# A change to a kernel

A Trainium2 kernel in raw Bass. Each change is traced through the code before it is run; then its result is given, and at the end why.

## The inputs

From the reference program:

~~~python
kernel_name = 'mk_dlrm_tower_d1_rec_r8_0af57e'
~~~

The reference program's inputs, by name, type and shape:

~~~text
r_bottom_mlp_out: float32 [2048, 128]
ids: int32 [2048, 27]
tbl_0: float32 [1000, 128]
tbl_1: float32 [12500, 128]
tbl_2: float32 [1250, 128]
tbl_3: float32 [125000, 128]
tbl_4: float32 [1000, 128]
tbl_5: float32 [12500, 128]
tbl_6: float32 [1250, 128]
tbl_7: float32 [1250, 128]
tbl_8: float32 [1000, 128]
tbl_9: float32 [12500, 128]
tbl_10: float32 [12500, 128]
tbl_11: float32 [12500, 128]
tbl_12: float32 [1000, 128]
tbl_13: float32 [1250, 128]
tbl_14: float32 [1000, 128]
tbl_15: float32 [1000, 128]
tbl_16: float32 [12500, 128]
tbl_17: float32 [12500, 128]
tbl_18: float32 [1250, 128]
tbl_19: float32 [12500, 128]
tbl_20: float32 [1250, 128]
tbl_21: float32 [1250, 128]
tbl_22: float32 [1250, 128]
tbl_23: float32 [1000, 128]
tbl_24: float32 [1250, 128]
tbl_25: float32 [1250, 128]
tbl_26: float32 [1000, 128]
W_top1: float32 [607, 512]
b_top1: float32 [512]
W_top2: float32 [512, 256]
b_top2: float32 [256]
W_top3: float32 [256, 1]
~~~

## The kernel

This version passes the check below.

~~~python
import concourse.bass as bass
from concourse import mybir
from contextlib import ExitStack
B = 2048
F = 27
D = 128
VOCAB = [1000, 12500, 1250, 125000, 1000, 12500, 1250, 1250, 1000, 12500, 12500, 12500, 1000, 1250,
         1000, 1000, 12500, 12500, 1250, 12500, 1250, 1250, 1250, 1000, 1250, 1250, 1000]
N1, N2 = 512, 256
PAIRS = F * (F - 1) // 2
ROWS = 125
SMALLEST = [f for f in range(F) if VOCAB[f] == 8 * ROWS]
NEXT = [f for f in range(F) if VOCAB[f] == 10 * ROWS]
HOT_TABLES = SMALLEST[:4] + NEXT[:1] + SMALLEST[4:6] + NEXT[1:2] + SMALLEST[6:]
HOT = len(HOT_TABLES)
GATHERED_TABLES = [f for f in range(F) if f not in HOT_TABLES]
GATHERED = len(GATHERED_TABLES)
ORDER = HOT_TABLES + GATHERED_TABLES
CHUNKS = [VOCAB[f] // ROWS for f in HOT_TABLES]
HALF = 128
HALVES = B // HALF
TILE = 2 * HALF
WINDOW = 4
WIDE = WINDOW * HALF
OWN = [[(0, 1)], [(2, 3), (4,)], [(5, 6), (7,)], [(8, 9)]]
PARTS = 2
MASKS = 5
SLOTS = 2
STAGES = 3
PAD = 32
PACK = 2
GRAM_ROWS = (PACK - 1) * PAD + F - 1
COLUMNS = 64
STRIPS = 128 // COLUMNS
STRIP = 16
SET = STRIPS * STRIP
SETS = HALF // SET
X_CHUNKS = 3
WEIGHT_LOADS = 6 + X_CHUNKS
SPLIT = 112
Y_COLUMNS = 32
Y_STRIPS = 128 // Y_COLUMNS
def spread(count, most):
    n = -(-count // most)
    sizes = [count // n + (i < count % n) for i in range(n)]
    return [(sum(sizes[:i]), size) for i, size in enumerate(sizes)]
GROUPS = spread(GATHERED, 4)
NG = len(GROUPS)
RING = 2 * NG
BLOCKS = [(F - X_CHUNKS - 3 * r, F - 1 - 3 * r) for r in range(-(-(F - 1) // X_CHUNKS))]
BLOCK_ROW = [sum(n for _, n in BLOCKS[:r]) for r in range(len(BLOCKS))]
X_ROWS = [sum(n for i, n in BLOCKS if i + c > 0) for c in range(X_CHUNKS)]
assert max(X_ROWS) <= 128
LAST = HALVES - 1
TILES = HALVES // 2
UNITS = TILES + 1
BANKS = 3
def used(n, b):
    return (n - b + BANKS - 1) // BANKS
LOOKUPS = [(ks, 0, m + 1) for m in range(WINDOW) for ks in OWN[m] if len(ks) == 2]
FRONT = len(LOOKUPS)
AFTER = []
for h in range(LAST):
    AFTER.append([len(LOOKUPS) + i for i in range(len(OWN[h % WINDOW]))])
    LOOKUPS += [(ks, h + 1, min(WINDOW, LAST - h)) for ks in OWN[h % WINDOW]]
ENTRIES = [CHUNKS[ks[0]] * len(ks) // 2 for ks, _, _ in LOOKUPS]
def entries_to(n):
    return sum(ENTRIES[:n])
def owner(entry):
    return max(n for n in range(len(LOOKUPS)) if entries_to(n) <= entry)
def lookup_fills(n):
    return [("lookup", n, k) for k in LOOKUPS[n][0]]
LATE = {ks[0]: m for m in range(WINDOW) for ks in OWN[m] if len(ks) == 1}
SPLITS = [k for k in range(HOT) if k not in LATE] + list(LATE)
EXTRA = [[k for k, m in LATE.items() if h <= m] for h in range(max(LATE.values()) + 1)]
EXTRA_IDS = [(h, k) for h, ks in enumerate(EXTRA) for k in ks]
def groups_of(h):
    return range(NG + (h < len(EXTRA)))
FRONT_ORDER = [("lookup", 0), ("lookup", 1), ("transpose", 0, 0), ("transpose", 0, 1), ("lookup", 2),
               ("transpose", 0, 2), ("transpose", 0, 3), ("transpose", 0, 4), ("transpose", 0, 5), ("lookup", 3)]
assert FRONT == 4 and NG == 5
FILLS = []
for what in FRONT_ORDER:
    FILLS += lookup_fills(what[1]) if what[0] == "lookup" else [what]
FRONT_FILLS = len(FILLS)
for h in range(HALVES):
    if h > 0:
        FILLS += [("transpose", h, g) for g in groups_of(h)]
    if h < LAST:
        for n in AFTER[h]:
            FILLS += lookup_fills(n)
NUMBER = {what: n for n, what in enumerate(FILLS)}
def transpose_fill(h, g):
    return NUMBER["transpose", h, g]
def lookup_fill(n, k):
    return NUMBER["lookup", n, k]
def on_scalar(fill):
    return fill < FRONT_FILLS or fill % 2 == 1
def unit_columns(u):
    if u < TILES - 1:
        return u % 2, 0, TILE
    return (TILES - 1) % 2, (u - TILES + 1) * HALF, HALF
def build(nc, tables, idx_d, hot_ids_d, bottom_d, w1_d, wa_d, wb_d, b1_d, w2_d, b2_d, w3_d, ident_d, rowid_d, out_d):
    fp32, i32 = mybir.dt.float32, mybir.dt.int32
    f32r = mybir.dt.float32r
    ALU = mybir.AluOpType
    ACT = mybir.ActivationFunctionType
    ctx = ExitStack()
    with ctx:
        def sb(name, shape, dt):
            return ctx.enter_context(nc.sbuf_tensor(name, shape, dt))
        def ps(name, shape):
            return ctx.enter_context(nc.psum_tensor(name, shape, fp32))
        def sem(name):
            return ctx.enter_context(nc.semaphore(name))
        idx = sb("idx", [128, HALVES * GATHERED + len(EXTRA_IDS)], i32)
        rows = sb("rows", [128, 2, GATHERED * D], fp32)
        eT = sb("eT", [128, HALF, PAD], fp32)
        eH = sb("eH", [128, HOT, WIDE], fp32)
        pairs = sb("pairs", [128, (F - 1) * HALF], fp32)
        x = sb("x", [128, 2, 2, X_CHUNKS * HALF], fp32)
        bottom = sb("bottom", [128, 2, TILE], fp32)
        parts = [sb(f"parts{k}", [128, PARTS, CHUNKS[k] * D], f32r) for k in range(HOT)]
        mask = sb("mask", [128, MASKS, 2 * WIDE], f32r)
        hot_i = sb("hot_i", [128, SLOTS, 2 * WIDE], i32)
        rowid = sb("rowid", [128, 8 + 10], fp32)
        ident = sb("ident", [128, 128], fp32)
        w1 = sb("w1", [128, X_CHUNKS + 1, N1], fp32)
        w2 = sb("w2", [128, N1 // 128, N2], fp32)
        w3 = sb("w3", [128, N2 // 128, Y_COLUMNS], fp32)
        b1 = sb("b1", [128, N1 // 128], fp32)
        b2 = sb("b2", [128, N2 // 128], fp32)
        h1 = sb("h1", [128, N1 // 128, TILE], fp32)
        wb = h1[:, 0:N1 // TILE, :].rearrange("p m s -> p (m s)")
        h2 = sb("h2", [128, N2 // 128, TILE], fp32)
        y = sb("y", [128, TILE // Y_STRIPS], fp32)
        col_bank = [ps(f"col_bank{b}", [128, 512]) for b in range(BANKS)]
        gram_bank = [ps(f"gram_bank{b}", [128, STRIP // PACK, 32 * PACK]) for b in range(BANKS)]
        mlp_bank = [ps(f"mlp_bank{b}", [128, 2, TILE]) for b in range(2)]
        extra_gathered = [sem(f"extra_gathered{h}") for h in range(len(EXTRA))]
        idx_loaded = sem("idx_loaded")
        gathered = [sem(f"gathered{s}") for s in range(RING)]
        rowid_loaded = sem("rowid_loaded")
        ident_loaded = sem("ident_loaded")
        weights_loaded = sem("weights_loaded")
        w1_summed = sem("w1_summed")
        pads_cleared = sem("pads_cleared")
        table_loaded = [sem(f"table_loaded{s}") for s in range(STAGES)]
        high_made = sem("high_made")
        low_made = sem("low_made")
        hot_ids_loaded = [sem(f"hot_ids_loaded{s}") for s in range(SLOTS)]
        masks_made = sem("masks_made")
        masks_used = sem("masks_used")
        col_full = [sem(f"col_full{b}") for b in range(BANKS)]
        col_copied = [sem(f"col_copied{b}") for b in range(BANKS)]
        hot_copied = sem("hot_copied")
        gram_full = [sem(f"gram_full{b}") for b in range(BANKS)]
        gram_copied = [sem(f"gram_copied{b}") for b in range(BANKS)]
        x_loaded = [sem(f"x_loaded{p}") for p in range(2)]
        last_x_loaded = sem("last_x_loaded")
        bottom_loaded = [sem(f"bottom_loaded{p}") for p in range(2)]
        l1_full = sem("l1_full")
        h1_made = sem("h1_made")
        l2_full = sem("l2_full")
        h2_made = sem("h2_made")
        l3_full = sem("l3_full")
        y_made = sem("y_made")
        y_stored = sem("y_stored")
        def rows_of(h, g):
            first, size = GROUPS[g]
            return rows[:, h % 2, first * D:(first + size) * D]
        def stage_of(k):
            at = SPLITS.index(k) % STAGES * 8 * D
            return pairs[:, at:at + CHUNKS[k] * D]
        def extra_row(h, k):
            at = (h % 2 * len(LATE) + list(LATE).index(k)) * D
            return h1[:, 2:4, :].rearrange("p m s -> p (m s)")[:, at:at + D]
        def row_of(k, c):
            at = c if CHUNKS[k] == 8 else 8 + c
            return rowid[0:ROWS, at:at + 1]
        def gathered_count(h, g):
            n = h * NG + g
            return 16 * sum(GROUPS[k % NG][1] for k in range(n % RING, n + 1, RING))
        def transposed(h, g):
            n = transpose_fill(h, g)
            if g == NG:
                ks = EXTRA[h]
                step = ks[1] - ks[0] if len(ks) == 2 else 1
                return eT[:, :, ks[0]:ks[-1] + 1:step], \
                    col_bank[n % BANKS][:, 0:len(ks) * HALF].rearrange("p (f s) -> p s f", s=HALF)
            return eT[:, :, HOT + GROUPS[g][0]:HOT + GROUPS[g][0] + GROUPS[g][1]], \
                col_bank[n % BANKS][:, 0:GROUPS[g][1] * HALF].rearrange("p (f s) -> p s f", s=HALF)
        def looked_up(n, k):
            _, _, wide = LOOKUPS[n]
            first = (WINDOW - wide) * HALF if n < FRONT else 0
            return eH[:, k, first:first + wide * HALF], col_bank[lookup_fill(n, k) % BANKS][:, 0:wide * HALF]
        def pairs_of(s, t, j):
            a = s * SET + t * STRIP
            return pairs[0:F - 1, :].rearrange("p (g s) -> p g s", s=HALF)[:, :, a + j:a + STRIP:PACK]
        def gram_of(b, t, j):
            row = COLUMNS * t + PAD * j
            return gram_bank[b][row:row + F - 1, :, j * (F - 1):(j + 1) * (F - 1)].rearrange("p q g -> p g q")
        def x_block(h, r):
            (i, n), row = BLOCKS[r], BLOCK_ROW[r]
            c = max(0, 1 - i)
            return x[row:row + n, h // 2 % 2, h % 2, c * HALF:X_CHUNKS * HALF], \
                pairs[0:n, (i + c - 1) * HALF:(i + X_CHUNKS - 1) * HALF]
        def layer1_out(u, m):
            if u == TILES:
                return (*col_bank, gram_bank[1].rearrange("p q g -> p (q g)"))[m][:, 0:HALF]
            _, at, size = unit_columns(u)
            return mlp_bank[m // 2][:, m % 2, at:at + size]
        def layer2_out(u, m):
            if u == TILES:
                return gram_bank[2].rearrange("p q g -> p (q g)")[:, m * HALF:(m + 1) * HALF]
            _, at, size = unit_columns(u)
            return mlp_bank[0][:, m, at:at + size]
        def layer3_out(u):
            _, _, size = unit_columns(u)
            if u == TILES:
                return gram_bank[0].rearrange("p q g -> p (q g)")[:, 0:size // Y_STRIPS]
            return mlp_bank[1][:, 0, 0:size // Y_STRIPS]
        block = ctx.enter_context(nc.Block())
        @block.gpsimd
        def _(pool):
            pool.wait_ge(idx_loaded, 16)
            for h in range(HALVES):
                for g, (first, size) in enumerate(GROUPS):
                    before = h * NG + g - RING
                    if before >= 0:
                        n = transpose_fill(before // NG, before % NG)
                        pool.wait_ge(col_full[n % BANKS], n // BANKS + 1)
                    if h >= 2 and g == 0:
                        last = (h - 1) * SETS - 1
                        pool.wait_ge(gram_full[last % BANKS], last // BANKS + 1)
                    for i in range(size):
                        f = first + i
                        pool.indirect_dma_start(
                            out=rows_of(h, g)[:, i * D:(i + 1) * D], out_offset=None, in_=tables[GATHERED_TABLES[f]],
                            in_offset=bass.IndirectOffsetOnAxis(ap=idx[:, h * GATHERED + f:h * GATHERED + f + 1], axis=0),
                        ).then_inc(gathered[(h * NG + g) % RING], 16)
                if h < len(EXTRA):
                    if h >= 2:
                        n = transpose_fill(h - 2, NG)
                        pool.wait_ge(col_full[n % BANKS], n // BANKS + 1)
                    for k in EXTRA[h]:
                        at = HALVES * GATHERED + EXTRA_IDS.index((h, k))
                        pool.indirect_dma_start(
                            out=extra_row(h, k), out_offset=None, in_=tables[HOT_TABLES[k]],
                            in_offset=bass.IndirectOffsetOnAxis(ap=idx[:, at:at + 1], axis=0),
                        ).then_inc(extra_gathered[h], 16)
            for b in range(BANKS):
                pool.wait_ge(gram_copied[b], STRIPS * used(HALVES * SETS, b))
            for r in range(2, len(BLOCKS), 3):
                out, src = x_block(LAST, r)
                pool.dma_start(out, src).then_inc(last_x_loaded, 16)
        @block.sync
        def _(sp):
            def load_table(k):
                src = tables[HOT_TABLES[k]].rearrange("(p c) d -> p (c d)", c=CHUNKS[k])
                for a, b in ((0, SPLIT), (SPLIT, ROWS)):
                    sp.dma_start(stage_of(k)[a:b, :], src[a:b, :]).then_inc(table_loaded[SPLITS.index(k) % STAGES], 16)
            def load_hot_ids(n):
                ks, _, wide = LOOKUPS[n]
                size = len(ks) * wide * HALF
                if n >= SLOTS:
                    sp.wait_ge(masks_made, entries_to(n - SLOTS + 1))
                src = hot_ids_d[n:n + 1, 0:size]
                sp.dma_start(hot_i[:, n % SLOTS, 0:size], src.broadcast_to([128, size])).then_inc(hot_ids_loaded[n % SLOTS], 16)
            def load_bottom(t):
                if t >= 2:
                    sp.wait_ge(l1_full, 2 * (t - 1))
                sp.dma_start(bottom[:, t % 2, :], bottom_d[:, t * TILE:(t + 1) * TILE]).then_inc(bottom_loaded[t % 2], 16)
            def load_x(h, blocks):
                for b in range(BANKS):
                    sp.wait_ge(gram_copied[b], STRIPS * used((h + 1) * SETS, b))
                for r in blocks:
                    out, src = x_block(h, r)
                    sp.dma_start(out, src).then_inc(x_loaded[h % 2], 16)
            def store_y(t):
                sp.wait_ge(y_made, UNITS if t == TILES - 1 else t + 1)
                parts_of_y = 2 if t == TILES - 1 else 1
                out = out_d[:, t * TILE:(t + 1) * TILE].rearrange("a (h c s) -> c (a h) s", h=parts_of_y, c=Y_STRIPS)
                src = y[0:128:Y_COLUMNS, :].rearrange("c (h s) -> c h s", h=parts_of_y)
                sp.dma_start(out, src).then_inc(y_stored, 16)
            sp.dma_start(idx[:, :], idx_d).then_inc(idx_loaded, 16)
            load_table(SPLITS[0])
            load_hot_ids(0)
            sp.dma_start(rowid[:, :], rowid_d).then_inc(rowid_loaded, 16)
            load_table(SPLITS[1])
            load_table(SPLITS[2])
            load_hot_ids(1)
            sp.dma_start(ident[:, :], ident_d).then_inc(ident_loaded, 16)
            for i in range(STAGES, HOT):
                sp.wait_ge(low_made, i - 1 if i == HOT - 1 else i - STAGES + 1)
                load_table(SPLITS[i])
                if i in (4, 6):
                    load_hot_ids(i // 2)
            load_hot_ids(FRONT)
            sp.dma_start(w1[:, X_CHUNKS, :], wa_d).then_inc(weights_loaded, 16)
            sp.dma_start(wb, wb_d).then_inc(weights_loaded, 16)
            for c in range(X_CHUNKS):
                sp.dma_start(w1[0:X_ROWS[c], c, :], w1_d[0:X_ROWS[c], c * N1:(c + 1) * N1]).then_inc(weights_loaded, 16)
            sp.dma_start(w2[:, :, :], w2_d.rearrange("(c p) n -> p c n", p=128)).then_inc(weights_loaded, 16)
            sp.dma_start(w3[:, :, :].rearrange("p c m -> p (c m)"), w3_d).then_inc(weights_loaded, 16)
            sp.dma_start(b1[:, :], b1_d).then_inc(weights_loaded, 16)
            sp.dma_start(b2[:, :], b2_d).then_inc(weights_loaded, 16)
            for n in range(FRONT + 1, AFTER[1][0] + 1):
                load_hot_ids(n)
            for h in range(HALVES):
                if h % 2 == 0:
                    load_bottom(h // 2)
                    if h >= 4:
                        store_y(h // 2 - 2)
                load_x(h, range(0, len(BLOCKS), 3) if h == LAST else range(len(BLOCKS)))
                if h + 1 < LAST:
                    for n in AFTER[h + 1][1:] + (AFTER[h + 2][:1] if h + 2 < LAST else []):
                        load_hot_ids(n)
            store_y(TILES - 2)
            store_y(TILES - 1)
            sp.wait_ge(y_stored, 16 * TILES)
        @block.scalar
        def _(act):
            def make_high(k):
                i = SPLITS.index(k)
                act.wait_ge(table_loaded[i % STAGES], 32 * (i // STAGES) + 32)
                nc.scalar.activation(parts[k][0:ROWS, 0, :], stage_of(k)[0:ROWS, :], ACT.Copy).then_inc(high_made, 1)
            def copy_lookup(n):
                for k in LOOKUPS[n][0]:
                    fill = lookup_fill(n, k)
                    if on_scalar(fill):
                        act.wait_ge(col_full[fill % BANKS], fill // BANKS + 1)
                        out, src = looked_up(n, k)
                        nc.scalar.activation(out, src, ACT.Copy).then_inc(col_copied[fill % BANKS], 1)
            def copy_transposed(h, g):
                fill = transpose_fill(h, g)
                if on_scalar(fill):
                    act.wait_ge(col_full[fill % BANKS], fill // BANKS + 1)
                    out, src = transposed(h, g)
                    nc.scalar.activation(out, src, ACT.Copy).then_inc(col_copied[fill % BANKS], 1)
            def place_hot(h, m):
                ks = [k for k in sum(OWN[m], ()) if h >= len(EXTRA) or k not in EXTRA[h]]
                at, first, last = (h - m - 1) % WINDOW * HALF, ks[0], ks[-1] + 1
                return nc.scalar.activation(eT[:, :, first:last].rearrange("p s f -> p f s"),
                                            eH[:, first:last, at:at + HALF], ACT.Copy)
            def place_early(h):
                for b in range(BANKS):
                    act.wait_ge(gram_full[b], used(h * SETS, b))
                for m in range(WINDOW):
                    if m != (h - 1) % WINDOW:
                        place_hot(h, m)
            def place_late(h):
                for n in AFTER[h - 1]:
                    for k in LOOKUPS[n][0]:
                        fill = lookup_fill(n, k)
                        act.wait_ge(col_copied[fill % BANKS], fill // BANKS + 1)
                place_hot(h, (h - 1) % WINDOW).then_inc(hot_copied, 1)
            def copy_pairs(h):
                if h > 0:
                    act.wait_ge(x_loaded[(h - 1) % 2], 16 * len(BLOCKS) * ((h - 1) // 2 + 1))
                else:
                    act.wait_ge(low_made, HOT)
                for s in range(SETS):
                    n = h * SETS + s
                    act.wait_ge(gram_full[n % BANKS], n // BANKS + 1)
                    for j in range(PACK):
                        last = nc.scalar.activation(pairs_of(s, 1, j), gram_of(n % BANKS, 1, j), ACT.Copy)
                    last.then_inc(gram_copied[n % BANKS], 1)
            def relu1(u, b):
                _, at, size = unit_columns(u)
                act.wait_ge(l1_full, 2 * u + b + 1)
                if u == 0 and b == 0:
                    act.wait_ge(w1_summed, 1)
                for m in range(2 * b, 2 * b + 2):
                    last = nc.scalar.activation(h1[:, m, at:at + size], layer1_out(u, m), ACT.Relu, bias=b1[:, m:m + 1])
                last.then_inc(h1_made, 1)
            def relu2(u):
                _, at, size = unit_columns(u)
                act.wait_ge(l2_full, u + 1)
                for m in range(2):
                    last = nc.scalar.activation(h2[:, m, at:at + size], layer2_out(u, m), ACT.Relu, bias=b2[:, m:m + 1])
                last.then_inc(h2_made, 1)
            def copy_y(u):
                _, at, size = unit_columns(u)
                act.wait_ge(l3_full, u + 1)
                if u > 0:
                    act.wait_ge(y_stored, 16 * min(u, TILES - 1))
                nc.scalar.activation(y[:, at // Y_STRIPS:(at + size) // Y_STRIPS], layer3_out(u), ACT.Copy).then_inc(y_made, 1)
            for k in SPLITS[0:3]:
                make_high(k)
            copy_lookup(0)
            for k in SPLITS[3:6]:
                make_high(k)
            copy_lookup(1)
            copy_transposed(0, 0)
            copy_transposed(0, 1)
            for k in SPLITS[6:8]:
                make_high(k)
            copy_lookup(2)
            for g in (2, 3, 4, 5):
                copy_transposed(0, g)
            for k in LATE:
                make_high(k)
            for m in range(WINDOW):
                for n in [n for n in range(FRONT) if LOOKUPS[n][0] in OWN[m]]:
                    if n == FRONT - 1:
                        copy_lookup(n)
                    for k in LOOKUPS[n][0]:
                        fill = lookup_fill(n, k)
                        act.wait_ge(col_copied[fill % BANKS], fill // BANKS + 1)
                last = place_hot(0, m)
            last.then_inc(hot_copied, 1)
            copy_pairs(0)
            place_early(1)
            for n in AFTER[0]:
                copy_lookup(n)
            place_late(1)
            for h in range(1, HALVES):
                for g in groups_of(h):
                    copy_transposed(h, g)
                if h % 2 == 0 and h >= 4:
                    copy_y(h // 2 - 2)
                copy_pairs(h)
                if h % 2 == 0:
                    relu1(h // 2 - 1, 0)
                elif h >= 3:
                    relu2(h // 2 - 1)
                if h < LAST:
                    place_early(h + 1)
                    for n in AFTER[h]:
                        copy_lookup(n)
                    place_late(h + 1)
                if h % 2 == 0:
                    relu1(h // 2 - 1, 1)
            for b in range(BANKS):
                act.wait_ge(gram_copied[b], STRIPS * used(HALVES * SETS, b))
            for r in range(1, len(BLOCKS), 3):
                out, src = x_block(LAST, r)
                nc.scalar.dma_start(out, src).then_inc(x_loaded[LAST % 2], 16)
            copy_y(TILES - 2)
            relu1(TILES - 1, 0)
            relu1(TILES - 1, 1)
            relu2(TILES - 1)
            for m in range(N1 // 128):
                act.wait_ge(l1_full, 2 * TILES + m + 1)
                nc.scalar.activation(h1[:, m, HALF:TILE], layer1_out(TILES, m), ACT.Relu, bias=b1[:, m:m + 1])\
                    .then_inc(h1_made, 1)
            relu2(TILES)
            for u in range(TILES - 1, UNITS):
                copy_y(u)
        @block.vector
        def _(dve):
            nc.vector.memset(eT[:, :, F:PAD], 0.0).then_inc(pads_cleared, 1)
            def make_masks(n, part=slice(None)):
                ks, _, wide = LOOKUPS[n]
                size = wide * HALF
                dve.wait_ge(hot_ids_loaded[n % SLOTS], 16 * (n // SLOTS) + 16)
                for c in range(ENTRIES[n])[part]:
                    entry = entries_to(n) + c
                    if entry >= MASKS:
                        old = owner(entry - MASKS)
                        at = entry - MASKS - entries_to(old)
                        if at < ENTRIES[old] - 1:
                            dve.wait_ge(masks_used, entries_to(old) - old + at + 1)
                        else:
                            fill = lookup_fill(old, LOOKUPS[old][0][-1])
                            dve.wait_ge(col_full[fill % BANKS], fill // BANKS + 1)
                    ids = hot_i[0:ROWS, n % SLOTS, 0:len(ks) * size]
                    if len(ks) == 2:
                        last = nc.vector.tensor_scalar(mask[0:ROWS, entry % MASKS, 0:2 * size], ids, row_of(ks[0], c), None,
                                                       ALU.is_equal)
                    else:
                        for i in range(2):
                            last = nc.vector.tensor_scalar(mask[0:ROWS, entry % MASKS, i * size:(i + 1) * size], ids,
                                                           row_of(ks[0], 2 * c + i), None, ALU.is_equal)
                    last.then_inc(masks_made, 1)
                    dve.drain()
            def copy_lookup(n):
                for k in LOOKUPS[n][0]:
                    fill = lookup_fill(n, k)
                    if not on_scalar(fill):
                        dve.wait_ge(col_full[fill % BANKS], fill // BANKS + 1)
                        dve.wait_ge(hot_copied, LOOKUPS[n][1])
                        out, src = looked_up(n, k)
                        nc.vector.tensor_copy(out, src).then_inc(col_copied[fill % BANKS], 1)
            def copy_transposed(h, g):
                fill = transpose_fill(h, g)
                if not on_scalar(fill):
                    dve.wait_ge(col_full[fill % BANKS], fill // BANKS + 1)
                    out, src = transposed(h, g)
                    nc.vector.tensor_copy(out, src).then_inc(col_copied[fill % BANKS], 1)
            def copy_pairs(h):
                if h > 0:
                    dve.wait_ge(x_loaded[(h - 1) % 2], 16 * len(BLOCKS) * ((h - 1) // 2 + 1))
                for s in range(SETS):
                    n = h * SETS + s
                    dve.wait_ge(gram_full[n % BANKS], n // BANKS + 1)
                    for j in range(PACK):
                        last = nc.vector.tensor_copy(pairs_of(s, 0, j), gram_of(n % BANKS, 0, j))
                    last.then_inc(gram_copied[n % BANKS], 1)
            dve.wait_ge(rowid_loaded, 16)
            def make_low(k):
                dve.wait_ge(high_made, SPLITS.index(k) + 1)
                nc.vector.tensor_tensor(parts[k][0:ROWS, 1, :], stage_of(k)[0:ROWS, :],
                                        parts[k][0:ROWS, 0, :].bitcast(fp32), ALU.subtract).then_inc(low_made, 1)
            for n in range(FRONT):
                for k in LOOKUPS[n][0]:
                    make_low(k)
                make_masks(n)
            def make_entries(first, end):
                for n in range(FRONT, len(LOOKUPS)):
                    a, b = max(first, entries_to(n)), min(end, entries_to(n + 1))
                    if a < b:
                        make_masks(n, slice(a - entries_to(n), b - entries_to(n)))
            def masks_behind_gram(h):
                n = AFTER[h][0]
                pair_used = entries_to(n + 1) + MASKS
                make_entries(entries_to(n) + MASKS, pair_used)
                copy_lookup(n)
                for single in AFTER[h][1:]:
                    make_entries(pair_used, entries_to(single + 1) + MASKS)
                    copy_lookup(single)
            for k in LATE:
                make_low(k)
            ahead = entries_to(FRONT) + MASKS
            make_entries(entries_to(FRONT), ahead - 2)
            copy_pairs(0)
            make_entries(ahead - 2, ahead)
            masks_behind_gram(0)
            dve.wait_ge(weights_loaded, 16 * WEIGHT_LOADS)
            nc.vector.tensor_tensor(w1[:, X_CHUNKS, :], w1[:, X_CHUNKS, :], wb, ALU.add).then_inc(w1_summed, 1)
            for h in range(1, HALVES):
                for g in groups_of(h):
                    copy_transposed(h, g)
                copy_pairs(h)
                if h < LAST:
                    masks_behind_gram(h)
        @block.tensor
        def _(pe):
            def fill_free(fill):
                if fill >= BANKS:
                    pe.wait_ge(col_copied[fill % BANKS], fill // BANKS)
            def look_up(n):
                ks, _, wide = LOOKUPS[n]
                size, chunks = wide * HALF, CHUNKS[ks[0]]
                for k in ks:
                    fill_free(lookup_fill(n, k))
                    if n < FRONT or k in LATE and n == AFTER[LATE[k]][1]:
                        pe.wait_ge(low_made, SPLITS.index(k) + 1)
                for c in range(chunks):
                    entry = entries_to(n) + c * len(ks) // 2
                    if len(ks) == 2 or c % 2 == 0:
                        pe.wait_ge(masks_made, entry + 1)
                    for i, k in enumerate(ks):
                        fill = lookup_fill(n, k)
                        at = (i if len(ks) == 2 else c % 2) * size
                        for part in range(PARTS):
                            last = nc.tensor.matmul(
                                col_bank[fill % BANKS][:, 0:size], parts[k][0:ROWS, part, c * D:(c + 1) * D],
                                mask[0:ROWS, entry % MASKS, at:at + size], start=(c == 0 and part == 0),
                                stop=(c == chunks - 1 and part == PARTS - 1))
                        if c == chunks - 1:
                            last.then_inc(col_full[fill % BANKS], 1)
                    if c < chunks - 1 and (len(ks) == 2 or c % 2 == 1):
                        last.then_inc(masks_used, 1)
            def transpose(h, g):
                fill = transpose_fill(h, g)
                if g == NG:
                    pe.wait_ge(extra_gathered[h], 16 * len(EXTRA[h]))
                    sources = [extra_row(h, k) for k in EXTRA[h]]
                else:
                    pe.wait_ge(gathered[(h * NG + g) % RING], gathered_count(h, g))
                    sources = [rows_of(h, g)[:, i * D:(i + 1) * D] for i in range(GROUPS[g][1])]
                fill_free(fill)
                for i, src in enumerate(sources):
                    last = nc.tensor.transpose(col_bank[fill % BANKS][:, i * HALF:(i + 1) * HALF], src, ident[:, :])
                last.then_inc(col_full[fill % BANKS], 1)
            def multiply_pairs(h):
                for g in groups_of(h)[-3:]:
                    fill = transpose_fill(h, g)
                    pe.wait_ge(col_copied[fill % BANKS], fill // BANKS + 1)
                pe.wait_ge(hot_copied, h + 1)
                for s in range(SETS):
                    n = h * SETS + s
                    if n >= BANKS:
                        pe.wait_ge(gram_copied[n % BANKS], STRIPS * (n // BANKS))
                    for q in range(STRIP // PACK):
                        for t in range(STRIPS):
                            a = s * SET + t * STRIP + q * PACK
                            last = nc.tensor.matmul(
                                gram_bank[n % BANKS][COLUMNS * t:COLUMNS * t + GRAM_ROWS, q, 0:PACK * (F - 1)],
                                eT[:, a:a + PACK, :].rearrange("p s f -> p (s f)")[:, 0:GRAM_ROWS],
                                eT[:, a:a + PACK, 1:F], start=True, stop=True)
                    last.then_inc(gram_full[n % BANKS], 1)
            def layer1(u, blocks):
                buf, at, size = unit_columns(u)
                for m in blocks:
                    if m == 0:
                        for half in ((0, 1) if u < TILES - 1 else (0,)):
                            pe.wait_ge(x_loaded[half], 16 * len(BLOCKS) * (u + 1))
                        pe.wait_ge(bottom_loaded[buf], 16 * (u // 2 + 1))
                        if u > 0:
                            pe.wait_ge(h2_made, u)
                    if m == 2 and u > 0:
                        pe.wait_ge(y_made, u)
                    nc.tensor.matmul(layer1_out(u, m), w1[:, X_CHUNKS, m * 128:(m + 1) * 128], bottom[:, buf, at:at + size],
                                     start=True, stop=False)
                    for c in range(X_CHUNKS):
                        k = X_ROWS[c]
                        last = nc.tensor.matmul(layer1_out(u, m).rearrange("p (h s) -> p h s", s=HALF),
                                                w1[0:k, c, m * 128:(m + 1) * 128],
                                                x[0:k, buf, at // HALF:(at + size) // HALF, c * HALF:(c + 1) * HALF],
                                                start=False, stop=(c == X_CHUNKS - 1))
                    if m % 2 == 1:
                        last.then_inc(l1_full, 1)
            def last_layer1_bottom():
                pe.wait_ge(gram_copied[1], STRIPS * used(HALVES * SETS, 1))
                for m in range(N1 // 128):
                    nc.tensor.matmul(layer1_out(TILES, m), w1[:, X_CHUNKS, m * 128:(m + 1) * 128],
                                     bottom[:, (TILES - 1) % 2, HALF:TILE], start=True, stop=False)
            def last_layer1_pairs():
                direct = sum(1 for r in range(len(BLOCKS)) if r % 3 != 2)
                pe.wait_ge(x_loaded[LAST % 2], 16 * (len(BLOCKS) * (TILES - 1) + direct))
                pe.wait_ge(last_x_loaded, 16 * (len(BLOCKS) - direct))
                for m in range(N1 // 128):
                    for c in range(X_CHUNKS):
                        k = X_ROWS[c]
                        last = nc.tensor.matmul(layer1_out(TILES, m), w1[0:k, c, m * 128:(m + 1) * 128],
                                                x[0:k, (TILES - 1) % 2, 1, c * HALF:(c + 1) * HALF],
                                                start=False, stop=(c == X_CHUNKS - 1))
                    last.then_inc(l1_full, 1)
            def layer2(u):
                _, at, size = unit_columns(u)
                pe.wait_ge(h1_made, 2 * u + (2 if u < TILES else 4))
                for m in range(N2 // 128):
                    for c in range(N1 // 128):
                        last = nc.tensor.matmul(layer2_out(u, m), w2[:, c, m * 128:(m + 1) * 128],
                                                h1[:, c, at:at + size], start=(c == 0), stop=(c == N1 // 128 - 1))
                last.then_inc(l2_full, 1)
            def layer3(u):
                _, at, size = unit_columns(u)
                pe.wait_ge(h2_made, u + 1)
                part = size // Y_STRIPS
                for c in range(N2 // 128):
                    for t in range(Y_STRIPS):
                        last = nc.tensor.matmul(layer3_out(u)[t * Y_COLUMNS:(t + 1) * Y_COLUMNS, :], w3[:, c, :],
                                                h2[:, c, at + t * part:at + (t + 1) * part],
                                                start=(c == 0), stop=(c == N2 // 128 - 1))
                last.then_inc(l3_full, 1)
            for what, *which in FRONT_ORDER:
                if what == "lookup":
                    look_up(*which)
                else:
                    if which[1] == 0:
                        pe.wait_ge(ident_loaded, 16)
                    transpose(*which)
            pe.wait_ge(pads_cleared, 1)
            multiply_pairs(0)
            for n in AFTER[0]:
                look_up(n)
            for h in range(1, LAST):
                for g in groups_of(h):
                    transpose(h, g)
                if h % 2 == 0:
                    if h >= 4:
                        layer3(h // 2 - 2)
                    if h == 2:
                        pe.wait_ge(weights_loaded, 16 * WEIGHT_LOADS)
                        pe.wait_ge(w1_summed, 1)
                    layer1(h // 2 - 1, range(2))
                elif h >= 3:
                    layer2(h // 2 - 1)
                multiply_pairs(h)
                for n in AFTER[h]:
                    look_up(n)
                if h % 2 == 0:
                    layer1(h // 2 - 1, range(2, 4))
            for g in range(NG):
                transpose(LAST, g)
            layer2(TILES - 2)
            multiply_pairs(LAST)
            layer3(TILES - 2)
            layer1(TILES - 1, range(4))
            last_layer1_bottom()
            layer2(TILES - 1)
            last_layer1_pairs()
            layer2(TILES)
            layer3(TILES - 1)
            layer3(TILES)
def kernel(**inputs):
    import numpy as np
    import concourse.bacc as bacc
    from concourse.bass_utils import run_bass_kernel_spmd
    nc = bacc.Bacc("TRN2", target_bir_lowering=False, num_devices=1)
    arrays = {}
    def put(name, a):
        a = np.ascontiguousarray(a)
        arrays[name] = a
        return nc.dram_tensor(name, a.shape, mybir.dt.from_np(a.dtype), kind="ExternalInput").ap()
    ids = np.asarray(inputs["ids"])
    w_top1 = np.asarray(inputs["W_top1"])
    w1_pairs = np.zeros((max(X_ROWS), X_CHUNKS, N1), w_top1.dtype)
    for (first, n), row in zip(BLOCKS, BLOCK_ROW):
        for i in range(max(first, 1), first + X_CHUNKS):
            for j in range(i):
                a, b = max(ORDER[i], ORDER[j]), min(ORDER[i], ORDER[j])
                w1_pairs[row + j, i - first] = w_top1[D + a * (a - 1) // 2 + b]
    hot_ids = np.zeros((len(LOOKUPS), 2 * WIDE), ids.dtype)
    for n, (ks, first, wide) in enumerate(LOOKUPS):
        part = ids[first * HALF:(first + wide) * HALF, [HOT_TABLES[k] for k in ks]]
        hot_ids[n, 0:part.size] = part.T.reshape(-1)
    w_top3 = np.asarray(inputs["W_top3"])
    w3_padded = np.zeros((128, N2 // 128, Y_COLUMNS), w_top3.dtype)
    w3_padded[:, :, 0] = w_top3.reshape(N2 // 128, 128).T
    gather_ids = ids[:, GATHERED_TABLES].reshape(HALVES, HALF, GATHERED).transpose(1, 0, 2)
    extra_ids = [ids[h * HALF:(h + 1) * HALF, [HOT_TABLES[k]]] for h, k in EXTRA_IDS]
    row_ids = [np.arange(128 * c, dtype=np.float32).reshape(128, c) for c in (8, 10)]
    tables = [put(f"in_tbl_{f}", inputs[f"tbl_{f}"]) for f in range(F)]
    args = [
        put("in_gather_ids", np.concatenate([gather_ids.reshape(HALF, -1)] + extra_ids, axis=1)),
        put("in_hot_ids", hot_ids),
        put("in_bottom", np.asarray(inputs["r_bottom_mlp_out"]).T),
        put("in_w1_pairs", w1_pairs.reshape(-1, X_CHUNKS * N1)),
        put("in_w1_bottom_a", w_top1[0:D]),
        put("in_w1_bottom_b", w_top1[D + PAIRS:]),
        put("in_b1", np.asarray(inputs["b_top1"]).reshape(N1 // 128, 128).T),
        put("in_w2", inputs["W_top2"]),
        put("in_b2", np.asarray(inputs["b_top2"]).reshape(N2 // 128, 128).T),
        put("in_w3", w3_padded.reshape(128, -1)),
        put("in_identity", np.eye(128, dtype=np.float32)),
        put("in_row_of_chunk", np.concatenate(row_ids, axis=1)),
    ]
    out = nc.dram_tensor("out_y", (1, B), mybir.dt.float32, kind="ExternalOutput").ap()
    build(nc, tables, *args, out)
    r = run_bass_kernel_spmd(nc, [arrays], core_ids=[0])
    return r.results[0]["out_y"].reshape(B, 1)
~~~

## The check

Each version is built for the chip and then run in the instruction-level simulator with its race detector on. The run must end, and the outputs must be finite and agree with the reference within bounds. A version can fail by a data race, a semaphore race, a deadlock, NaN or inf, wrong values, a read of memory that it has not written, or a refusal by the build. The simulator fills memory that was never written with NaN and refuses most reads of bytes that still belong to an earlier tile.

## Change 1, to the kernel above

~~~diff
--- before.py
+++ after.py
@@ -217,8 +217,9 @@
             return mlp_bank[0][:, m, at:at + size]
         def layer3_out(u):
             _, _, size = unit_columns(u)
-            if u == TILES:
-                return gram_bank[0].rearrange("p q g -> p (q g)")[:, 0:size // Y_STRIPS]
+            if u >= TILES - 2:
+                first = {TILES - 2: 0, TILES - 1: TILE // Y_STRIPS, TILES: (TILE + HALF) // Y_STRIPS}[u]
+                return gram_bank[0].rearrange("p q g -> p (q g)")[:, first:first + size // Y_STRIPS]
             return mlp_bank[1][:, 0, 0:size // Y_STRIPS]
         block = ctx.enter_context(nc.Block())
         @block.gpsimd
@@ -310,14 +311,14 @@
             for h in range(HALVES):
                 if h % 2 == 0:
                     load_bottom(h // 2)
-                    if h >= 4:
-                        store_y(h // 2 - 2)
+                    if h >= 6:
+                        store_y(h // 2 - 3)
                 load_x(h, range(0, len(BLOCKS), 3) if h == LAST else range(len(BLOCKS)))
                 if h + 1 < LAST:
                     for n in AFTER[h + 1][1:] + (AFTER[h + 2][:1] if h + 2 < LAST else []):
                         load_hot_ids(n)
-            store_y(TILES - 2)
-            store_y(TILES - 1)
+            for t in range(TILES - 3, TILES):
+                store_y(t)
             sp.wait_ge(y_stored, 16 * TILES)
         @block.scalar
         def _(act):
@@ -368,7 +369,7 @@
                     last.then_inc(gram_copied[n % BANKS], 1)
             def relu1(u, b):
                 _, at, size = unit_columns(u)
-                act.wait_ge(l1_full, 2 * u + b + 1)
+                act.wait_ge(l1_full, 2 * u + (1 if b == 1 else 2))
                 if u == 0 and b == 0:
                     act.wait_ge(w1_summed, 1)
                 for m in range(2 * b, 2 * b + 2):
@@ -419,12 +420,12 @@
                 for g in groups_of(h):
                     copy_transposed(h, g)
                 if h % 2 == 0 and h >= 4:
+                    relu2(h // 2 - 2)
+                elif h % 2 == 1 and h >= 3:
+                    relu1(h // 2 - 1, 0)
+                copy_pairs(h)
+                if h % 2 == 1 and h >= 5:
                     copy_y(h // 2 - 2)
-                copy_pairs(h)
-                if h % 2 == 0:
-                    relu1(h // 2 - 1, 0)
-                elif h >= 3:
-                    relu2(h // 2 - 1)
                 if h < LAST:
                     place_early(h + 1)
                     for n in AFTER[h]:
@@ -437,9 +438,10 @@
             for r in range(1, len(BLOCKS), 3):
                 out, src = x_block(LAST, r)
                 nc.scalar.dma_start(out, src).then_inc(x_loaded[LAST % 2], 16)
+            relu2(TILES - 2)
+            relu1(TILES - 1, 1)
+            relu1(TILES - 1, 0)
             copy_y(TILES - 2)
-            relu1(TILES - 1, 0)
-            relu1(TILES - 1, 1)
             relu2(TILES - 1)
             for m in range(N1 // 128):
                 act.wait_ge(l1_full, 2 * TILES + m + 1)
@@ -595,14 +597,14 @@
             def layer1(u, blocks):
                 buf, at, size = unit_columns(u)
                 for m in blocks:
-                    if m == 0:
+                    if m == 2:
                         for half in ((0, 1) if u < TILES - 1 else (0,)):
                             pe.wait_ge(x_loaded[half], 16 * len(BLOCKS) * (u + 1))
                         pe.wait_ge(bottom_loaded[buf], 16 * (u // 2 + 1))
-                        if u > 0:
-                            pe.wait_ge(h2_made, u)
-                    if m == 2 and u > 0:
-                        pe.wait_ge(y_made, u)
+                        if u > 1:
+                            pe.wait_ge(y_made, u - 1)
+                    if m == 0 and u > 0:
+                        pe.wait_ge(h2_made, u)
                     nc.tensor.matmul(layer1_out(u, m), w1[:, X_CHUNKS, m * 128:(m + 1) * 128], bottom[:, buf, at:at + size],
                                      start=True, stop=False)
                     for c in range(X_CHUNKS):
@@ -640,6 +642,10 @@
             def layer3(u):
                 _, at, size = unit_columns(u)
                 pe.wait_ge(h2_made, u + 1)
+                if u < TILES - 2:
+                    pe.wait_ge(h1_made, 2 * (u + 1) + 1)
+                elif u == TILES - 2:
+                    pe.wait_ge(gram_copied[0], STRIPS * used(HALVES * SETS, 0))
                 part = size // Y_STRIPS
                 for c in range(N2 // 128):
                     for t in range(Y_STRIPS):
@@ -662,26 +668,30 @@
                 for g in groups_of(h):
                     transpose(h, g)
                 if h % 2 == 0:
-                    if h >= 4:
-                        layer3(h // 2 - 2)
                     if h == 2:
                         pe.wait_ge(weights_loaded, 16 * WEIGHT_LOADS)
                         pe.wait_ge(w1_summed, 1)
-                    layer1(h // 2 - 1, range(2))
+                    layer1(h // 2 - 1, (2,))
                 elif h >= 3:
-                    layer2(h // 2 - 1)
+                    if h >= 5:
+                        layer3(h // 2 - 2)
+                    layer1(h // 2 - 1, (1,))
                 multiply_pairs(h)
                 for n in AFTER[h]:
                     look_up(n)
                 if h % 2 == 0:
-                    layer1(h // 2 - 1, range(2, 4))
+                    layer1(h // 2 - 1, (3, 0))
+                elif h >= 3:
+                    layer2(h // 2 - 1)
             for g in range(NG):
                 transpose(LAST, g)
+            layer3(TILES - 3)
+            layer1(TILES - 2, (1,))
+            multiply_pairs(LAST)
             layer2(TILES - 2)
-            multiply_pairs(LAST)
+            last_layer1_bottom()
+            layer1(TILES - 1, (2, 3, 0, 1))
             layer3(TILES - 2)
-            layer1(TILES - 1, range(4))
-            last_layer1_bottom()
             layer2(TILES - 1)
             last_layer1_pairs()
             layer2(TILES)
~~~

### Trace

1. The diff, hunk by hunk.
- `layer3_out`: units 6, 7 and 8 now write `gram_bank[0]` at columns 0:64, 64:96 and 96:128.
- SP: `store_y` runs one tile later, and the tail stores tiles 5 to 7.
- `relu1`: half b=1 waits for `l1_full` 2u+1, and b=0 for 2u+2.
- ACT loop: `relu2` moves to even h, `relu1(.,0)` and `copy_y` to odd h.
- ACT tail: `relu2(6)`, `relu1(7,1)`, `relu1(7,0)`, `copy_y(6)`, `relu2(7)`.
- `layer1`: the x, bottom and `y_made` waits move to m=2, and the `h2_made` wait stays at m=0.
- `layer3`: new waits on `h1_made` or `gram_copied[0]`.
- PE loop and tail: blocks run 2, then 3 and 0, then 1; `last_layer1_bottom()` now precedes `layer1(7)`.

2. Constants: HALVES=16, LAST=15, TILES=8, UNITS=9, SETS=4, BANKS=3, `len(BLOCKS)`=9. Unit 7 has buf 1, columns 0:128; unit 8 has buf 1, columns 128:256.

3. `l1_full` order. The increment sits at `if m % 2 == 1`, so m=3 raises it to 2u+1 and m=1 to 2u+2. ACT runs `relu1(u,1)` at the end of h=2u+2 and `relu1(u,0)` at h=2u+3. The waits 2u+1 and 2u+2 match banks 1 and 0. `load_bottom(t)` waits for 2(t-1), reached only by m=1 of unit t-2, the last reader of that buffer.

4. Does `layer3(v)` overwrite live data in `mlp_bank[1]`? It runs at h=2v+5, when the bank holds `layer1(v+1)` m=2,3. Its wait `h1_made, 2 * (u + 1) + 1` is met first by `relu1(v+1,1)`. For v=0 that is 3: two from unit 0, then `relu1(1,1)`. For v=5 it is 13. The next writer, `layer1(v+2)` m=2, waits for `y_made` v+1, set by `copy_y(v)`. For u=1 no y is pending, and `layer2(0)` has already waited for `h1_made` 2, which covers `relu1(0,1)`. This bank is guarded.

5. `mlp_bank[0]`: `layer2(u)` waits for `h1_made` 2u+2, hence for `relu1(u,0)`; `layer1(u+1)` m=0 waits for `h2_made` u+1, hence for `relu2(u)`. Splitting m=0 from m=1 leaves each accumulation group whole, because m=0 has stopped before m=1's `start=True` clears bits.

6. h1 and h2 reuse. `relu1(u,1)` needs `layer1(u,3)`, behind `layer2(u-1)` on PE, where matmuls complete in program order. `relu2(v)` needs `layer2(v)`, behind `layer3(v-1)`. `relu1(0,1)` writes over `extra_row` storage, but `transpose(2,5)` precedes `layer1(0)` on PE. `relu1(0,0)` still waits for `w1_summed`. These orders hold.

7. Can the shifted loop lock? At h=5, PE `layer3(0)` needs `h2_made` 1 (ACT, h=4) and `h1_made` 3 (end of ACT h=4, fed by PE h=4). ACT `relu1(1,0)` then needs `layer1(1,1)`, which has no further wait. `copy_y(0)` comes after `copy_pairs(5)`; SP stores y 0 at h=6. At h=13, `copy_y(4)` needs `y_stored` 64, and `store_y(3)` is at SP h=12. SP h=14 waits for `y_made` 5, from ACT h=13. No cycle appears.

8. x reuse: `load_x(2u+4)` waits for the grams of half 2u+4, issued on PE after `layer1(u,1)` at h=2u+3. The x buffer is safe.

9. Tail on PE: `layer3(5)`, `layer1(6,(1,))`, `multiply_pairs(15)`, `layer2(6)`, `last_layer1_bottom()`, `layer1(7,(2,3,0,1))`. The function `last_layer1_bottom` reads `bottom[:, (TILES - 1) % 2, HALF:TILE]`, that is, buf 1 of tile 7. Who waits for that DMA? `load_bottom(7)` increments `bottom_loaded[1]` to 64. The only wait on that semaphore is in `layer1`, under `if m == 2`; the one for 64 belongs to u=7. In the old order `layer1(7)` ran first, so its wait covered this read. Now the read comes first. The last earlier wait on `bottom_loaded[1]` was u=5, for 48.

10. Might another chain cover it? `last_layer1_bottom` waits only for `gram_copied[1]`. That depends on `copy_pairs(15)`, which waits for `x_loaded[0]` of half 14. SP issues those x loads after `load_bottom(7)` on the same queue, but the Trainium skill's DMA page says completion is not FIFO per issuing engine and that the completion semaphore is the ordering to use. Every later chain likewise proves that the bottom load was issued, not that it landed. The PE read of `bottom` is therefore unordered against the DMA write. In time the DMA most likely lands long before, so values would be right, but the detector has an unordered pair.

11. `gram_bank[0]` in the tail. `layer3(6)` waits for `gram_copied[0]` 2·22=44, the final count, so gram readers are finished. Does `layer3(7)` collide with `copy_y(6)`? It waits for `h2_made` 8, from `relu2(7)`, behind `copy_y(6)` on ACT; ordered.

12. `layer3(8)` writes columns 96:128 of the same bank after `h2_made` 9, from `relu2(8)`. ACT then runs `copy_y(7)`, which reads columns 64:96 after `l3_full` 8 and `y_stored` 112. Nothing makes `layer3(8)` wait for `copy_y(7)`, nor the reverse: `l3_full` 8 is met by `layer3(7)` alone. Both cover all four quadrants of the bank. The Trainium skill's PSUM page calls a TensorE write and a ScalarE read in one bank and quadrant a collision even at disjoint columns. Formerly unit 7 used `mlp_bank[1]` and unit 8 `gram_bank[0]`, so this pair is new, and both sides become ready right after `relu2(8)`.

13. Remaining: `store_y(7)` waits for `y_made` 9 and `copy_y(8)` writes y columns 32:64, disjoint from `copy_y(7)`. The column ranges fit 512, and the new output slices keep the old partition strips, so no build refusal is seen.

14. Weighing: the schedule closes without a deadlock and the arithmetic is preserved. Two unordered pairs remain: the tile 7 bottom DMA against `last_layer1_bottom`, met first and lacking an ordering wait on every schedule, and `layer3(8)` against `copy_y(7)` in `gram_bank[0]`. The forecast is a report from the race detector.

Verdict before the run: it fails with a data race (chance of passing: 4 in 100).

### Result

The version failed with a data race.

~~~text
RaceCondition: Single-core race (core 0)
READ(bottom) without proper synchronization with prior op WRITE(bottom) that updates bottom_loaded1 to 64, but this READ only waited on bottom_loaded1 >= 48. The prior op is SDMA packets on HWDGE queue of SP (qSPDynamicHW) engines 0,1,2,3,4,5,6,7,8,9,10,11,12,13,14,15 (#196 on engine 0).
Prior Instruction I-1257 :  SP DMACopy wait:S[l1_full]>=12 out=[dt.float32@bottom_set+256:[[512, 128], [1, 256]]] in=[dt.float32@in_bottom_set+1792:[[2048, 128], [1, 256]]] queue=qSPDynamicHW mode=Copy oob_is_err=True cce_op=AluOpType.bypass single_packet=False ant_dge_precooked=True  update:S[bottom_loaded1]+=16
Current Instruction I-5826 :  PE Matmult wait:S[gram_copied1]>=42 out=[dt.float32@col_bank0_set:[[512, 128], [1, 128]]] in=[dt.float32@bottom_set+384:[[512, 128], [1, 128]], dt.float32@w1_set+1536:[[2048, 128], [1, 128]]] start_tensor_calc=True stop_tensor_calc=False tile_size=(128, 128) tile_position=(0, 0) 
~~~

## Trying a fix

Steps 9 and 10 found it: I-5826, the Matmult of `last_layer1_bottom`, waits only for `gram_copied1` 42, while I-1257 brings `bottom_loaded1` to 64 and PE had waited for 48. PE must wait for 64 there. Step 12's pair in `gram_bank[0]` needs separate banks.

~~~diff
--- before.py
+++ after.py
@@ -218,6 +218,6 @@
         def layer3_out(u):
             _, _, size = unit_columns(u)
-            if u >= TILES - 2:
-                first = {TILES - 2: 0, TILES - 1: TILE // Y_STRIPS, TILES: (TILE + HALF) // Y_STRIPS}[u]
+            if u in (TILES - 2, TILES):
+                first = {TILES - 2: 0, TILES: (TILE + HALF) // Y_STRIPS}[u]
                 return gram_bank[0].rearrange("p q g -> p (q g)")[:, first:first + size // Y_STRIPS]
             return mlp_bank[1][:, 0, 0:size // Y_STRIPS]
@@ -618,4 +618,5 @@
             def last_layer1_bottom():
                 pe.wait_ge(gram_copied[1], STRIPS * used(HALVES * SETS, 1))
+                pe.wait_ge(bottom_loaded[(TILES - 1) % 2], 16 * ((TILES - 1) // 2 + 1))
                 for m in range(N1 // 128):
                     nc.tensor.matmul(layer1_out(TILES, m), w1[:, X_CHUNKS, m * 128:(m + 1) * 128],
~~~

The new wait for 64 covers tile 7's whole load, issued once `l1_full` reaches 12, so it cannot lock. Unit 7 returns to `mlp_bank[1]`: `layer3(7)` waits for `h2_made` 8, behind `relu1(7,1)` on ACT, and nothing writes that bank afterwards. `layer3(8)` is behind `copy_y(6)` through `h2_made` 9. The other tail counts close, leaving only the risk of an overlooked pair in the reordered loop. Chance of passing: 90 in 100.

The patched version passed the check.

The run confirms that the wait for 64 cures the reported race and that the patch locks nothing. It does not prove the `layer3_out` hunk, which no run tested alone, and the patched version was not run on a chip. Unit 7's move to `gram_bank[0]` is given up. "needs separate banks" is too strong: a wait for `y_made` 8 before `layer3(TILES)` would also order step 12's pair.

## Why change 1 failed

The Trainium skill's DMA page decides: only the full completion count shows the data landed. Before the change, the wait inside `layer1(TILES - 1, range(4))` ran first and covered this read. The chip is exposed too: half 14's x loads have 26 down to 2 partitions, so by that page's k rule at most 14 engines, and show nothing about engines 14 and 15. Stale data is likely rare; not run.

The trace in hindsight. The forecast of the failure was right, and step 9 decided it. The result also bears out step 10, since no other chain ordered the read.

Step 6 is false in "`relu2(v)` needs `layer2(v)`, behind `layer3(v-1)`": `layer2(TILES)` precedes `layer3(TILES - 1)`. Unit 8 is safe there because it writes h2 columns 128:256 while unit 7 reads 0:128, and `layer3(6)` comes earlier on PE.

Step 1 is false in saying that the `y_made` wait moves to m=2: it stood under `if m == 2 and u > 0` before, and the change lowers its count from `u` to `u - 1`. Step 4 uses the new count, so nothing later rests on the slip.

Step 12's second fault is sound by the code and the PSUM page: `layer3(8)` is released by `relu2(8)`, before `copy_y(7)` on ACT, in one bank. No run reported it: the first stopped at the `bottom` race, and the patched version already lacks the pair, with unit 7 in `mlp_bank[1]` and units 6 and 8 in `gram_bank[0]`.

To carry over. When calls on one engine are reordered, list each semaphore wait that an earlier call made on behalf of a later one, and check that every read of a DMA-filled buffer still follows a wait for that DMA's full count.
